# A change to a kernel

A Trainium2 kernel in raw Bass. Each change is traced through the code before it is run; then its result is given, and at the end why.

## The inputs

From the reference program:

~~~python
kernel_name = 'mk_rec_standalone_d1_rec_r8_07e430'
~~~

The reference program's inputs, by name, type and shape:

~~~text
r_dense_x: float32 [2048, 13]
r_sparse_idx: int32 [2048, 26, 4]
L0_rec_emb_tables: float32 [26, 12500, 64]
L0_rec_bot_W0: float32 [512, 13]
L0_rec_bot_b0: float32 [512]
L0_rec_bot_W1: float32 [256, 512]
L0_rec_bot_b1: float32 [256]
L0_rec_bot_W2: float32 [64, 256]
L0_rec_bot_b2: float32 [64]
L0_rec_top_W0: float32 [512, 415]
L0_rec_top_b0: float32 [512]
L0_rec_top_W1: float32 [256, 512]
L0_rec_top_b1: float32 [256]
L0_rec_top_W2: float32 [1, 256]
L0_rec_top_b2: float32 [1]
~~~

## The kernel

This version passes the check below. Lines that stand in the diff are not repeated here, as marked.

~~~python
from contextlib import ExitStack
# ... lines 2 to 33 stand in the diff
        def ps(name, shape):
# ... lines 35 to 85 stand in the diff
        bot2_relu = sem("bot2_relu")
        bot3_done = sem("bot3_done")
        x_ready = sem("x_ready")
        z_done = sem("z_done")
        z_copied_act = sem("z_copied_act")
        z_copied_dve = sem("z_copied_dve")
        top1_done = sem("top1_done")
        top1_relu = sem("top1_relu")
        top2_done = sem("top2_done")
# ... lines 95 to 150 stand in the diff
            act.dma_start(bb2_sb[:, :], bb2).then_inc(bot_loaded, 16)
            act.dma_start(tw0x_sb[0:dim, :], tw0x).then_inc(top_loaded, 16)
            act.dma_start(tw0x_sb[dim:dim + 1, :], tb0.rearrange("(a n) -> a n", a=1)).then_inc(top_loaded, 16)
            act.dma_start(tw0z_sb[:, :, :], tw0z).then_inc(top_loaded, 16)
            act.dma_start(tw1_sb[:, :, :], tw1).then_inc(top_loaded, 16)
# ... lines 156 to 304 stand in the diff
    import numpy as np
    import concourse.bacc as bacc
# ... lines 307 to 313 stand in the diff
        return w.T.reshape(w.shape[1] // P, P, w.shape[0]).transpose(1, 0, 2)
    def by_partition(b):
        return np.asarray(b).reshape(-1, P).T
    top_w0 = np.asarray(L0_rec_top_W0)
    top_w0z = np.zeros((P, -(-vectors // 4), top_w0.shape[0]), top_w0.dtype)
# ... lines 319 to 325 stand in the diff
        "bb0": np.asarray(L0_rec_bot_b0),
        "bw1": transposed(L0_rec_bot_W1),
        "bb1": by_partition(L0_rec_bot_b1),
        "bw2": transposed(L0_rec_bot_W2),
        "bb2": np.asarray(L0_rec_bot_b2).reshape(-1, 1),
        "tw0x": top_w0[:, :dim].T,
        "tw0z": top_w0z,
        "tb0": np.asarray(L0_rec_top_b0),
        "tw1": transposed(L0_rec_top_W1),
        "tb1": by_partition(L0_rec_top_b1),
        "tw2": transposed(L0_rec_top_W2),
        "tb2": np.asarray(L0_rec_top_b2),
    }
    arrays = {f"in_{name}": np.ascontiguousarray(a) for name, a in arrays.items()}
    nc = bacc.Bacc("TRN2", target_bir_lowering=False, num_devices=1)
    args = [nc.dram_tensor(name, a.shape, mybir.dt.from_np(a.dtype), kind="ExternalInput").ap() for name, a in arrays.items()]
    out = nc.dram_tensor("out_y", (samples, 1), F32, kind="ExternalOutput").ap()
    dlrm_kernel(nc, *args, out)
    return run_bass_kernel_spmd(nc, [arrays], core_ids=[0]).results[0]["out_y"]
~~~

## The check

Each version is built for the chip and then run in the instruction-level simulator with its race detector on. The run must end, and the outputs must be finite and agree with the reference within bounds. A version can fail by a data race, a semaphore race, a deadlock, NaN or inf, wrong values, a read of memory that it has not written, or a refusal by the build. The simulator fills memory that was never written with NaN and refuses most reads of bytes that still belong to an earlier tile. The race detector takes semaphore waits and drains, with what follows from them, as order. Queue order serves between TensorE's matmuls and transposes, except in the row-tile case below; on another engine it does not order a compute instruction's write after an earlier compute instruction's read, whatever the distance. It also counts as data races, when nothing orders them, two engines on one PSUM bank and 32-partition quadrant, reads included; two matmuls from different row tiles of one tiling mode into one bank and quadrant; and two Pool instructions in which different Q7 cores both read or both write the same 16 partitions, the cores being counted from each operand's start partition. A wait on an engine's compute instruction covers its earlier compute instructions. Most reads of SBUF or PSUM bytes last written under another tensor's name are refused, padding included.

## Change 1, to the kernel above

~~~diff
--- before.py
+++ after.py
@@ -2,32 +2,49 @@
 import concourse.bass as bass
 from concourse import mybir
 F32 = mybir.dt.float32
+BF16 = mybir.dt.bfloat16
 I32 = mybir.dt.int32
 ALU = mybir.AluOpType
 ACT = mybir.ActivationFunctionType
+AX = mybir.AxisListType
 P = 128
 Q = 32
 ACT_SAMPLES, DVE_SAMPLES = (0, 1), (2, 3)
 def dlrm_kernel(nc, dense, sparse_idx, emb, bw0, bb0, bw1, bb1, bw2, bb2, tw0x, tw0z, tb0, tw1, tb1, tw2, tb2, out):
-    dense_in, steps, lanes = dense.shape
+    dense_in, groups, lanes = dense.shape
     samples, tables, lookups = sparse_idx.shape
     rows_per_table = emb.shape[1]
     dim = emb.shape[2]
-    assert lanes == Q and lookups * lanes == P and steps * lanes == samples
+    assert lanes == P and groups * lanes == samples
     vectors = tables + 1
-    pairs = tables // 2
-    assert 2 * dim == P and tables % 2 == 0 and vectors <= Q
+    assert 2 * dim == P and vectors <= Q
     h1, h2 = bw0.shape[1], bw1.shape[2]
     t1, t2 = tw0x.shape[1], tw1.shape[2]
     kb1, kb2, kt1, kt2 = h1 // P, h2 // P, t1 // P, t2 // P
-    ring = 4
-    groups = steps // ring
-    wide = ring * lanes
+    assert kb1 == kt1 == 4 and kb2 == kt2 == 2
     column_sets = -(-vectors // 4)
-    quads = lanes // 4
+    fetched_tables = tables - 1
+    kept = tables - 1
+    pairs = -(-fetched_tables // 2)
+    assert fetched_tables == 2 * pairs - 1 and pairs == 13
+    quads = [range(0, 4), range(4, 8), range(8, 12), range(12, 13)]
+    ids_a, ids_b = 7, pairs - 7
+    turns = 8
+    fours = lanes // turns // 4
+    chunk_rows = 125
+    chunks = rows_per_table // chunk_rows
+    assert chunk_rows * chunks == rows_per_table
+    batch = 5
+    batches = chunks // batch
+    ring = 5
+    early = 4
+    assert batches == 4 * ring == early + 2 * 8
+    pieces = 4
+    piece = chunks // pieces
     emb_rows = emb.rearrange("t r d -> (t r) d")
-    idx_by_lane = sparse_idx.rearrange("(p u) t l -> p (u t l)", u=steps)
-    per_step = tables * lookups
+    kept_rows = emb[kept].rearrange("(p c) d -> p c d", c=chunks)
+    idx_by_lane = sparse_idx.rearrange("(p g) t l -> p (g t l)", g=groups)
+    per_group = tables * lookups
     with ExitStack() as ctx:
         def sb(name, shape, dt=F32):
             return ctx.enter_context(nc.sbuf_tensor(name, shape, dt))
@@ -35,51 +52,64 @@
             return ctx.enter_context(nc.psum_tensor(name, shape, F32))
         def sem(name):
             return ctx.enter_context(nc.semaphore(name))
-        raw_idx = sb("raw_idx", [P, steps * per_step], I32)
-        row_ids = sb("row_ids", [P, ring, tables], I32)
-        table_base_int = sb("table_base_int", [P, tables], I32)
-        table_base = sb("table_base", [P, tables])
-        fetched = sb("fetched", [P, ring, tables, dim])
-        lane_sum = sb("lane_sum", [P, lanes])
-        vec = sb("vec", [dim + 1, ring, lanes, Q])
-        z = sb("z", [P, column_sets, ring, lanes])
-        dense_sb = sb("dense_sb", [dense_in + 1, steps * lanes])
+        raw_idx = sb("raw_idx", [P, groups * per_group], I32)
+        row_ids = sb("row_ids", [P, tables, lookups], I32)
+        base_int = sb("base_int", [P, tables, lookups], I32)
+        table_base = sb("table_base", [P, tables, lookups])
+        fetched = sb("fetched", [P, pairs, 2, lookups, dim])
+        sums = sb("sums", [P, pairs, 2, dim])
+        identity = sb("identity", [P, P])
+        ones = sb("ones", [P, P])
+        zeros = sb("zeros", [P, P], BF16)
+        vec = sb("vec", [dim + 1, lanes, Q])
+        z = sb("z", [P, column_sets, lanes])
+        raw_piece = sb("raw_piece", [chunk_rows, 2, piece, dim])
+        high_mid = sb("high_mid", [chunk_rows, chunks, 2 * dim], BF16)
+        low = sb("low", [chunk_rows, chunks, dim], BF16)
+        row_int = sb("row_int", [chunk_rows, chunks], I32)
+        row_of = sb("row_of", [chunk_rows, chunks])
+        onehot = sb("onehot", [chunk_rows, ring * batch, lookups * lanes], BF16)
+        spread = sb("spread", [P, lookups, lanes])
+        mid_sums = sb("mid_sums", [dim, lookups, lanes])
+        part_sums = sb("part_sums", [dim, 3, lanes])
+        high_mid_sum = sb("high_mid_sum", [dim, lanes])
+        dense_sb = sb("dense_sb", [dense_in + 1, groups * lanes])
         bw0_sb = sb("bw0_sb", [dense_in + 1, h1])
         bw1_sb = sb("bw1_sb", [P, kb1, h2])
         bb1_sb = sb("bb1_sb", [P, kb2])
         bw2_sb = sb("bw2_sb", [P, kb2, dim])
         bb2_sb = sb("bb2_sb", [dim, 1])
-        bh1 = sb("bh1", [P, kb1, wide])
-        bh2 = sb("bh2", [P, kb2, wide])
+        bh1 = sb("bh1", [P, kb1, lanes])
+        bh2 = sb("bh2", [P, kb2, lanes])
         tw0x_sb = sb("tw0x_sb", [dim + 1, t1])
         tw0z_sb = sb("tw0z_sb", [P, column_sets, t1])
         tw1_sb = sb("tw1_sb", [P, kt1, t2])
         tb1_sb = sb("tb1_sb", [P, kt2])
         tw2_sb = sb("tw2_sb", [P, kt2, 1])
         tb2_sb = sb("tb2_sb", [1, 1])
-        th1 = sb("th1", [P, kt1, wide])
-        th2 = sb("th2", [P, kt2, wide])
-        y = sb("y", [1, lanes, steps])
-        sums_ps = [ps(f"sums_ps{i}", [P, pairs, lanes]) for i in range(2)]
-        z_ps = ps("z_ps", [P, quads, P])
-        top1_ps = ps("top1_ps", [P, kt1, wide])
-        top2_ps = ps("top2_ps", [P, kt2 + 1, wide])
-        bot1_ps = ps("bot1_ps", [P, kb1, wide])
-        bot2_ps = ps("bot2_ps", [P, kb2 + 1, wide])
-        idx_first = sem("idx_first")
-        idx_rest = sem("idx_rest")
+        th1 = sb("th1", [P, kt1, lanes])
+        th2 = sb("th2", [P, kt2, lanes])
+        y = sb("y", [1, lanes, groups])
+        pair_ps = ps("pair_ps", [P, 4, lanes])
+        z_ps = [ps(f"z_ps{i}", [P, fours, P]) for i in range(2)]
+        index_ps = ps("index_ps", [P, lookups, lanes])
+        high_mid_ps = ps("high_mid_ps", [P, lookups, lanes])
+        low_ps = ps("low_ps", [P, lookups, lanes])
+        first_ps = ps("first_ps", [P, kt1, lanes])
+        rest_ps = ps("rest_ps", [P, 4, lanes])
+        idx_in = sem("idx_in")
         ones_set = sem("ones_set")
         bot_loaded = sem("bot_loaded")
         top_loaded = sem("top_loaded")
         base_made = sem("base_made")
-        sum_cleared = sem("sum_cleared")
-        sum_made = sem("sum_made")
-        vec_set = sem("vec_set")
+        rows_made = sem("rows_made")
+        identity_made = sem("identity_made")
+        consts_set = sem("consts_set")
         ids_ready = sem("ids_ready")
-        gathered = [sem(f"gathered{i}") for i in range(ring)]
-        summed = sem("summed")
-        even_copied = sem("even_copied")
-        odd_copied = sem("odd_copied")
+        gathered = [sem(f"gathered{k}") for k in range(pairs)]
+        reduced = sem("reduced")
+        quad_done = sem("quad_done")
+        quad_copied = sem("quad_copied")
         bot1_done = sem("bot1_done")
         bot1_relu = sem("bot1_relu")
         bot2_done = sem("bot2_done")
@@ -95,56 +125,78 @@
         top2_relu = sem("top2_relu")
         top3_done = sem("top3_done")
         y_ready = sem("y_ready")
+        piece_in = [sem(f"piece_in{i}") for i in range(2)]
+        high_made = sem("high_made")
+        rest_made = sem("rest_made")
+        mid_made = sem("mid_made")
+        low_made = sem("low_made")
+        spread_made = sem("spread_made")
+        index_done = sem("index_done")
+        onehot_made = sem("onehot_made")
+        onehot_used = sem("onehot_used")
+        mid_copied = sem("mid_copied")
+        parts_summed = sem("parts_summed")
+        high_mid_added = sem("high_mid_added")
+        kept_ready = sem("kept_ready")
         stored = sem("stored")
         block = ctx.enter_context(nc.Block())
-        first = ring * per_step
-        def z_from(r, q):
-            return z_ps[r * Q:(r + 1) * Q, :, r * Q + q:r * Q + 4 * column_sets:4].rearrange("p n j -> p j n")
-        def z_to(s, r, q):
-            return z[q * Q:(q + 1) * Q, :, s, r:lanes:4]
+        def z_from(turn, r, q):
+            return z_ps[turn % 2][r * Q:(r + 1) * Q, :, r * Q + q:r * Q + 4 * column_sets:4].rearrange("p n j -> p j n")
+        def z_to(turn, r, q):
+            return z[q * Q:(q + 1) * Q, :, turn * 4 * fours + r:(turn + 1) * 4 * fours:4]
         @block.sync
         def _(sp):
-            for q in range(4):
-                sp.dma_start(raw_idx[q * Q:(q + 1) * Q, 0:first], idx_by_lane[:, 0:first]).then_inc(idx_first, 16)
-            for q in range(4):
-                sp.dma_start(raw_idx[q * Q:(q + 1) * Q, first:], idx_by_lane[:, first:]).then_inc(idx_rest, 16)
+            sp.dma_start(raw_idx[:, :], idx_by_lane).then_inc(idx_in, 16)
+            for n in range(pieces):
+                if n >= 2:
+                    sp.wait_ge(low_made, n - 1)
+                sp.dma_start(raw_piece[:, n % 2, :, :], kept_rows[:, n * piece:(n + 1) * piece, :]).then_inc(piece_in[n % 2], 16)
             sp.wait_ge(y_ready, groups)
-            sp.dma_start(out.rearrange("(a n) c -> a (n c)", a=1), y.rearrange("a p u -> a (p u)")).then_inc(stored, 16)
+            sp.dma_start(out.rearrange("(a n) c -> a (n c)", a=1), y.rearrange("a p g -> a (p g)")).then_inc(stored, 16)
             sp.wait_ge(stored, 16)
         @block.gpsimd
         def _(pool):
-            pool.iota(table_base_int[:, :], pattern=[[rows_per_table, tables]], base=0, channel_multiplier=0).then_inc(base_made, 1)
+            pool.iota(base_int[:, :, :], pattern=[[rows_per_table, tables], [0, lookups]], base=0,
+                      channel_multiplier=0).then_inc(base_made, 1)
             pool.wait_ge(base_made, 1)
-            pool.tensor_copy(table_base[:, :], table_base_int[:, :]).then_inc(base_made, 1)
-            pool.memset(lane_sum[:, :], 0.0).then_inc(sum_cleared, 1)
-            pool.wait_ge(sum_cleared, 1)
-            for q in range(4):
-                part = lane_sum[q * Q:(q + 1) * Q, :]
-                pool.affine_select(out=part, in_=part, compare_op=ALU.not_equal, fill=1.0, base=0,
-                                   pattern=[[-1, lanes]], channel_multiplier=1).then_inc(sum_made, 1)
-            def gather_step(s):
-                for t in range(tables):
-                    pool.indirect_dma_start(
-                        out=fetched[:, s, t, :], out_offset=None, in_=emb_rows,
-                        in_offset=bass.IndirectOffsetOnAxis(ap=row_ids[:, s, t:t + 1], axis=0),
-                    ).then_inc(gathered[s], 16)
-            pool.wait_ge(sum_made, 4)
-            for s in range(ring):
-                pool.wait_ge(ids_ready, s + 1)
-                gather_step(s)
-            due = [pool.alloc_register("due_even"), pool.alloc_register("due_odd")]
-            pool.reg_mov(due[0], ring + 1)
+            pool.tensor_copy(table_base[:, :, :], base_int[:, :, :]).then_inc(base_made, 1)
+            pool.iota(row_int[:, :], pattern=[[1, chunks]], base=0, channel_multiplier=chunks).then_inc(rows_made, 1)
+            pool.wait_ge(rows_made, 1)
+            pool.tensor_copy(row_of[:, :], row_int[:, :]).then_inc(rows_made, 1)
+            pool.memset(identity[:, :], 0.0).then_inc(identity_made, 1)
+            pool.wait_ge(identity_made, 1)
+            pool.affine_select(out=identity[:, :], in_=identity[:, :], compare_op=ALU.not_equal, fill=1.0, base=0,
+                               pattern=[[-1, P]], channel_multiplier=1).then_inc(identity_made, 1)
+            pool.wait_ge(rows_made, 2)
+            pool.wait_ge(identity_made, 2)
+            def gather(pair_range):
+                for k in pair_range:
+                    for t in range(2 * k, min(2 * k + 2, fetched_tables)):
+                        for l in range(lookups):
+                            pool.indirect_dma_start(
+                                out=fetched[:, k, t % 2, l, :], out_offset=None, in_=emb_rows,
+                                in_offset=bass.IndirectOffsetOnAxis(ap=row_ids[:, t, l:l + 1], axis=0),
+                            ).then_inc(gathered[k], 16)
+            pool.wait_ge(ids_ready, 1)
+            gather(range(0, ids_a))
+            pool.wait_ge(ids_ready, 2)
+            gather(range(ids_a, pairs))
+            due_a = pool.alloc_register("due_a")
+            due_b = pool.alloc_register("due_b")
+            pool.reg_mov(due_a, 3)
             with pool.Fori(1, groups):
-                for s in range(ring):
-                    pool.wait_ge(ids_ready, due[s % 2])
-                    pool.reg_add(due[1 - s % 2], due[s % 2], 1)
-                    gather_step(s)
+                pool.wait_ge(ids_ready, due_a)
+                pool.reg_add(due_b, due_a, 1)
+                gather(range(0, ids_a))
+                pool.wait_ge(ids_ready, due_b)
+                pool.reg_add(due_a, due_b, 1)
+                gather(range(ids_a, pairs))
         @block.scalar
         def _(act):
             act.dma_start(bw0_sb[0:dense_in, :], bw0).then_inc(bot_loaded, 16)
             act.dma_start(bw0_sb[dense_in:dense_in + 1, :], bb0.rearrange("(a n) -> a n", a=1)).then_inc(bot_loaded, 16)
             act.wait_ge(ones_set, 1)
-            act.dma_start(dense_sb[0:dense_in, :], dense.rearrange("k u p -> k (u p)")).then_inc(bot_loaded, 16)
+            act.dma_start(dense_sb[0:dense_in, :], dense.rearrange("k g p -> k (g p)")).then_inc(bot_loaded, 16)
             act.dma_start(bw1_sb[:, :, :], bw1).then_inc(bot_loaded, 16)
             act.dma_start(bb1_sb[:, :], bb1).then_inc(bot_loaded, 16)
             act.dma_start(bw2_sb[:, :, :], bw2).then_inc(bot_loaded, 16)
@@ -156,149 +208,278 @@
             act.dma_start(tb1_sb[:, :], tb1).then_inc(top_loaded, 16)
             act.dma_start(tw2_sb[:, :, :], tw2).then_inc(top_loaded, 16)
             act.dma_start(tb2_sb[:, :], tb2.rearrange("(a n) -> a n", a=1)).then_inc(top_loaded, 16)
+            for n in range(pieces):
+                part = slice(n * piece, (n + 1) * piece)
+                act.wait_ge(piece_in[n % 2], 16 * (n // 2 + 1))
+                act.activation(high_mid[:, part, 0:dim], raw_piece[:, n % 2, :, :], ACT.Copy).then_inc(high_made, 1)
+                act.wait_ge(rest_made, n + 1)
+                act.activation(high_mid[:, part, dim:2 * dim], raw_piece[:, n % 2, :, :], ACT.Copy).then_inc(mid_made, 1)
             act.wait_ge(top_loaded, 16 * 7)
-            def step(u, s):
-                act.wait_ge(summed, u + 1)
-                act.activation(vec[0:dim, s, :, 2:vectors:2].rearrange("p b k -> p k b"),
-                               sums_ps[s % 2][dim:P, :, :], ACT.Copy).then_inc(odd_copied, 1)
-                act.wait_ge(z_done, u + 1)
-                for r in ACT_SAMPLES:
-                    for q in range(4):
-                        last = act.activation(z_to(s, r, q), z_from(r, q), ACT.Copy)
-                last.then_inc(z_copied_act, 1)
-            with act.Fori(0, groups) as g:
-                for s in range(ring):
-                    step(ring * g + s, s)
+            def copy_mid(g):
+                act.wait_ge(onehot_used, batches * g + batches)
+                act.activation(mid_sums[:, :, :], high_mid_ps[dim:P, :, :], ACT.Copy).then_inc(mid_copied, 1)
+            def group(g, build):
+                for n, quad in enumerate(quads):
+                    first, count = 2 * quad[0] + 1, len(quad)
+                    act.wait_ge(quad_done, len(quads) * g + (n + 1))
+                    last = act.activation(vec[0:dim, :, first:first + 2 * count:2].rearrange("p b k -> p k b"),
+                                          pair_ps[0:dim, 0:count, :], ACT.Copy)
+                    if count > 1:
+                        last = act.activation(vec[0:dim, :, first + 1:first + 2 * count:2].rearrange("p b k -> p k b"),
+                                              pair_ps[dim:P, 0:count, :], ACT.Copy)
+                    last.then_inc(quad_copied, 1)
+                if build:
+                    copy_mid(g + 1)
+                for turn in range(turns):
+                    act.wait_ge(z_done, turns * g + (turn + 1))
+                    for r in ACT_SAMPLES:
+                        for q in range(4):
+                            last = act.activation(z_to(turn, r, q), z_from(turn, r, q), ACT.Copy)
+                    last.then_inc(z_copied_act, 1)
                 act.wait_ge(top3_done, g + 1)
-                act.activation(y[0:1, :, bass.ds(ring * g, ring)].rearrange("a b s -> a s b"),
-                               top2_ps[0:1, kt2, :].rearrange("a (s b) -> a s b", s=ring),
+                act.activation(y[0:1, :, bass.ds(g, 1)].rearrange("a b g -> a (b g)"), rest_ps[0:1, 3, :],
                                ACT.Sigmoid, bias=tb2_sb[0:1, 0:1]).then_inc(y_ready, 1)
+            copy_mid(0)
+            with act.Fori(0, groups - 1) as g:
+                group(g, True)
+            group(groups - 1, False)
         @block.vector
         def _(dve):
             dve.memset(dense_sb[:, :], 1.0).then_inc(ones_set, 1)
-            def make_ids(column, s):
-                for l in range(lookups):
-                    part = slice(l * Q, (l + 1) * Q)
-                    picked = raw_idx[part, bass.ds(column, per_step)].rearrange("p (t l) -> p t l", l=lookups)[:, :, l]
-                    last = dve.tensor_tensor(row_ids[part, s, :], picked, table_base[part, :], ALU.add)
-                last.then_inc(ids_ready, 1)
+            def make_ids(column, half):
+                at = slice(0, 2 * ids_a) if half == 0 else slice(2 * ids_a, fetched_tables)
+                index = raw_idx[:, bass.ds(column, per_group)].rearrange("p (t l) -> p t l", l=lookups)
+                dve.tensor_tensor(row_ids[:, at, :], index[:, at, :], table_base[:, at, :], ALU.add).then_inc(ids_ready, 1)
+            def spread_indices(column):
+                index = raw_idx[:, bass.ds(column, per_group)].rearrange("p (t l) -> p l t", l=lookups)[:, :, kept:kept + 1]
+                dve.tensor_tensor(spread[:, :, :], index.to_broadcast([P, lookups, lanes]),
+                                  identity[:, :].unsqueeze(1).to_broadcast([P, lookups, lanes]),
+                                  ALU.mult).then_inc(spread_made, 1)
+            def make_onehot(n):
+                for k in range(batch):
+                    c = n * batch + k
+                    last = dve.tensor_scalar(onehot[:, n % ring * batch + k, :],
+                                             index_ps[0:chunk_rows, :, :].rearrange("p l b -> p (l b)"),
+                                             row_of[:, c:c + 1], None, ALU.is_equal)
+                last.then_inc(onehot_made, 1)
+            def reduce(g, k, next_column):
+                tables_here = min(2, fetched_tables - 2 * k)
+                dve.wait_ge(gathered[k], 16 * lookups * tables_here * (g + 1))
+                dve.tensor_reduce(sums[:, k, 0:tables_here, :],
+                                  fetched[:, k, 0:tables_here, :, :].rearrange("p t l d -> p t d l"),
+                                  AX.X, ALU.add).then_inc(reduced, 1)
+                if next_column is not None and k == ids_a - 1:
+                    make_ids(next_column, 0)
+                if next_column is not None and k == pairs - 1:
+                    make_ids(next_column, 1)
+            def add_parts(g):
+                dve.wait_ge(mid_copied, g + 1)
+                for n, rows in enumerate((high_mid_ps[0:dim, :, :], mid_sums[:, :, :], low_ps[0:dim, :, :])):
+                    last = dve.tensor_reduce(part_sums[:, n, :], rows.rearrange("p l b -> p b l"), AX.X, ALU.add)
+                last.then_inc(parts_summed, 1)
+                dve.wait_ge(parts_summed, g + 1)
+                dve.tensor_tensor(high_mid_sum[:, :], part_sums[:, 0, :], part_sums[:, 1, :], ALU.add).then_inc(high_mid_added, 1)
+                dve.wait_ge(high_mid_added, g + 1)
+                dve.tensor_tensor(vec[0:dim, :, 1 + kept], high_mid_sum[:, :], part_sums[:, 2, :], ALU.add).then_inc(kept_ready, 1)
+            def relus_bottom(g):
+                dve.wait_ge(bot1_done, g + 1)
+                dve.tensor_scalar(bh1[:, :, :], first_ps[:, :, :], 0.0, None, ALU.max).then_inc(bot1_relu, 1)
+                dve.wait_ge(bot2_done, g + 1)
+                for m in range(kb2):
+                    last = dve.tensor_scalar(bh2[:, m, :], rest_ps[:, m, :], bb1_sb[:, m:m + 1], 0.0, ALU.add, ALU.max)
+                last.then_inc(bot2_relu, 1)
+                dve.wait_ge(bot3_done, g + 1)
+                dve.tensor_scalar(vec[0:dim, :, 0], rest_ps[0:dim, 2, :], bb2_sb[:, 0:1], 0.0, ALU.add,
+                                  ALU.max).then_inc(x_ready, 1)
+            def relus_top(g):
+                dve.wait_ge(top1_done, g + 1)
+                dve.tensor_scalar(th1[:, :, :], first_ps[:, :, :], 0.0, None, ALU.max).then_inc(top1_relu, 1)
+                dve.wait_ge(top2_done, g + 1)
+                for m in range(kt2):
+                    last = dve.tensor_scalar(th2[:, m, :], rest_ps[:, m, :], tb1_sb[:, m:m + 1], 0.0, ALU.add, ALU.max)
+                last.then_inc(top2_relu, 1)
+            def group(g, reduced_before, build, prepare):
+                next_column = (g + 1) * per_group if build else None
+                for k in range(reduced_before, 4):
+                    reduce(g, k, next_column)
+                for k in range(4, 12):
+                    if build:
+                        for n in range(early + 2 * (k - 4), early + 2 * (k - 4) + 2):
+                            dve.wait_ge(onehot_used, batches * g + (batches + n - ring + 1))
+                            make_onehot(n)
+                    if k >= reduced_before:
+                        reduce(g, k, next_column)
+                if prepare:
+                    spread_indices((g + 2) * per_group)
+                reduce(g, pairs - 1, next_column)
+                for turn in range(turns):
+                    dve.wait_ge(z_done, turns * g + (turn + 1))
+                    for r in DVE_SAMPLES:
+                        for q in range(4):
+                            last = dve.tensor_copy(z_to(turn, r, q), z_from(turn, r, q))
+                    last.then_inc(z_copied_dve, 1)
+                if build:
+                    add_parts(g + 1)
+                if prepare:
+                    dve.wait_ge(index_done, g + 3)
+                    for n in range(early):
+                        dve.wait_ge(onehot_used, batches * g + (2 * batches + n - ring + 1))
+                        make_onehot(n)
+                relus_top(g)
+                if build:
+                    relus_bottom(g + 1)
             dve.wait_ge(base_made, 2)
-            dve.wait_ge(idx_first, 16 * 4)
-            for s in range(ring):
-                make_ids(s * per_step, s)
-            dve.memset(vec[0:dim, :, :, vectors:Q], 0.0)
-            dve.memset(vec[dim:dim + 1, :, :, 0], 1.0).then_inc(vec_set, 1)
+            dve.wait_ge(idx_in, 16)
+            make_ids(0, 0)
+            make_ids(0, 1)
+            dve.memset(ones[:, :], 1.0)
+            dve.memset(zeros[:, :], 0.0)
+            dve.memset(vec[0:dim, :, vectors:Q], 0.0)
+            dve.memset(vec[dim:dim + 1, :, 0], 1.0).then_inc(consts_set, 1)
+            dve.wait_ge(identity_made, 2)
+            spread_indices(0)
             dve.wait_ge(bot_loaded, 16 * 7)
             dve.wait_ge(top_loaded, 16 * 7)
-            dve.wait_ge(idx_rest, 16 * 4)
-            def relus_bottom(g):
-                dve.wait_ge(bot1_done, g + 1)
-                dve.tensor_scalar(bh1[:, :, :], bot1_ps[:, :, :], 0.0, None, ALU.max).then_inc(bot1_relu, 1)
-                dve.wait_ge(bot2_done, g + 1)
-                for m in range(kb2):
-                    last = dve.tensor_scalar(bh2[:, m, :], bot2_ps[:, m, :], bb1_sb[:, m:m + 1], 0.0, ALU.add, ALU.max)
-                last.then_inc(bot2_relu, 1)
-                dve.wait_ge(bot3_done, g + 1)
-                dve.tensor_scalar(vec[0:dim, :, :, 0], bot2_ps[0:dim, kb2, :].rearrange("p (s b) -> p s b", s=ring),
-                                  bb2_sb[:, 0:1], 0.0, ALU.add, ALU.max).then_inc(x_ready, 1)
-            def step(u, s, next_column):
-                dve.wait_ge(summed, u + 1)
-                dve.tensor_copy(vec[0:dim, s, :, 1:vectors:2].rearrange("p b k -> p k b"),
-                                sums_ps[s % 2][0:dim, :, :]).then_inc(even_copied, 1)
-                if next_column is not None:
-                    make_ids(next_column, s)
-                dve.wait_ge(z_done, u + 1)
-                for r in DVE_SAMPLES:
-                    for q in range(4):
-                        last = dve.tensor_copy(z_to(s, r, q), z_from(r, q))
-                last.then_inc(z_copied_dve, 1)
-            def relus_top(g):
-                dve.wait_ge(top1_done, g + 1)
-                dve.tensor_scalar(th1[:, :, :], top1_ps[:, :, :], 0.0, None, ALU.max).then_inc(top1_relu, 1)
-                dve.wait_ge(top2_done, g + 1)
-                for m in range(kt2):
-                    last = dve.tensor_scalar(th2[:, m, :], top2_ps[:, m, :], tb1_sb[:, m:m + 1], 0.0, ALU.add, ALU.max)
-                last.then_inc(top2_relu, 1)
-            with dve.Fori(0, groups - 1) as g:
-                relus_bottom(g)
-                for s in range(ring):
-                    u = ring * g + s
-                    step(u, s, (u + ring) * per_step)
-                relus_top(g)
-            relus_bottom(groups - 1)
-            for s in range(ring):
-                step(steps - ring + s, s, None)
-            relus_top(groups - 1)
+            relus_bottom(0)
+            for n in range(pieces):
+                part = slice(n * piece, (n + 1) * piece)
+                raw = raw_piece[:, n % 2, :, :]
+                dve.wait_ge(high_made, n + 1)
+                dve.tensor_tensor(raw, raw, high_mid[:, part, 0:dim], ALU.subtract).then_inc(rest_made, 1)
+                dve.wait_ge(mid_made, n + 1)
+                dve.tensor_tensor(low[:, part, :], raw, high_mid[:, part, dim:2 * dim], ALU.subtract).then_inc(low_made, 1)
+            dve.wait_ge(rows_made, 2)
+            dve.wait_ge(index_done, 1)
+            for n in range(batches):
+                if n >= ring:
+                    dve.wait_ge(onehot_used, n - ring + 1)
+                make_onehot(n)
+                if n % 2 == 1 and n >= batches - 16:
+                    reduce(0, (n - (batches - 16)) // 2, per_group)
+            spread_indices(per_group)
+            add_parts(0)
+            dve.wait_ge(index_done, 2)
+            for n in range(early):
+                dve.wait_ge(onehot_used, batches + n - ring + 1)
+                make_onehot(n)
+            group(0, 8, True, True)
+            with dve.Fori(1, groups - 2) as g:
+                group(g, 0, True, True)
+            group(groups - 2, 0, True, False)
+            group(groups - 1, 0, False, False)
         @block.tensor
         def _(pe):
-            def bottom(g, column):
+            def bottom(g):
                 for m in range(kb1):
-                    last = pe.matmul(bot1_ps[:, m, :], bw0_sb[:, m * P:(m + 1) * P], dense_sb[:, bass.ds(column, wide)],
+                    last = pe.matmul(first_ps[:, m, :], bw0_sb[:, m * P:(m + 1) * P], dense_sb[:, bass.ds(g * lanes, lanes)],
                                      start=True, stop=True)
                 last.then_inc(bot1_done, 1)
                 pe.wait_ge(bot1_relu, g + 1)
                 for m in range(kb2):
                     for k in range(kb1):
-                        last = pe.matmul(bot2_ps[:, m, :], bw1_sb[:, k, m * P:(m + 1) * P], bh1[:, k, :],
+                        last = pe.matmul(rest_ps[:, m, :], bw1_sb[:, k, m * P:(m + 1) * P], bh1[:, k, :],
                                          start=(k == 0), stop=(k == kb1 - 1))
                 last.then_inc(bot2_done, 1)
                 pe.wait_ge(bot2_relu, g + 1)
                 for k in range(kb2):
-                    last = pe.matmul(bot2_ps[0:dim, kb2, :], bw2_sb[:, k, :], bh2[:, k, :],
+                    last = pe.matmul(rest_ps[0:dim, 2, :], bw2_sb[:, k, :], bh2[:, k, :],
                                      start=(k == 0), stop=(k == kb2 - 1))
                 last.then_inc(bot3_done, 1)
-            def step(g, u, s):
-                pe.wait_ge(gathered[s], 16 * tables * (g + 1))
-                for k in range(pairs):
-                    last = pe.matmul(sums_ps[s % 2][:, k, :],
-                                     fetched[:, s, 2 * k:2 * k + 2, :].rearrange("p t d -> p (t d)"),
-                                     lane_sum[:, :], start=True, stop=True)
-                last.then_inc(summed, 1)
-                if s == 0:
-                    pe.wait_ge(x_ready, g + 1)
-                else:
-                    pe.wait_ge(z_copied_act, u)
-                    pe.wait_ge(z_copied_dve, u)
-                pe.wait_ge(even_copied, u + 1)
-                pe.wait_ge(odd_copied, u + 1)
-                for n in range(quads):
-                    four = vec[0:dim, s, 4 * n:4 * n + 4, :]
-                    last = pe.matmul(z_ps[:, n, :].rearrange("p (b j) -> p b j", b=4)[:, :, 0:4 * column_sets],
-                                     four.rearrange("p b i -> p (b i)"), four[:, :, 0:4 * column_sets],
-                                     start=True, stop=True)
-                last.then_inc(z_done, 1)
+            def broadcast_indices(g):
+                pe.wait_ge(spread_made, g + 1)
+                pe.matmul(index_ps[:, :, :].rearrange("p l b -> p (l b)"), ones[:, :],
+                          spread[:, :, :].rearrange("p l b -> p (l b)"), start=True, stop=True).then_inc(index_done, 1)
+            high_mid_out = high_mid_ps[:, :, :].rearrange("p l b -> p (l b)")
+            low_out = low_ps[0:dim, :, :].rearrange("p l b -> p (l b)")
+            both = ((high_mid, high_mid_out), (low, low_out))
+            def add_batch(first_chunk, slot, opens, closes):
+                for k in range(batch):
+                    for weights, rows in both:
+                        w = weights[:, bass.ds(first_chunk + k, 1), :].rearrange("p c d -> p (c d)")
+                        last = pe.matmul(rows, w, onehot[:, slot * batch + k, :],
+                                         start=(opens and k == 0), stop=(closes and k == batch - 1))
+                last.then_inc(onehot_used, 1)
+            def add_round(n, made, opens=False, closes=False):
+                for slot in range(ring):
+                    pe.wait_ge(onehot_made, made + (slot + 1))
+                    add_batch((n * ring + slot) * batch, slot, opens and slot == 0, closes and slot == ring - 1)
+            def transposes(g, n):
+                if n > 0:
+                    pe.wait_ge(quad_copied, len(quads) * g + n)
+                for k in quads[n]:
+                    pe.wait_ge(reduced, pairs * g + (k + 1))
+                    width = P if k < pairs - 1 else dim
+                    last = pe.matmul(pair_ps[0:width, k - quads[n][0], :],
+                                     sums[:, k, 0:width // dim, :].rearrange("p t d -> p (t d)"),
+                                     identity[:, :], start=True, stop=True)
+                last.then_inc(quad_done, 1)
+            def gram(g):
+                pe.wait_ge(x_ready, g + 1)
+                pe.wait_ge(kept_ready, g + 1)
+                pe.wait_ge(quad_copied, len(quads) * (g + 1))
+                for turn in range(turns):
+                    if turn >= 2:
+                        pe.wait_ge(z_copied_act, turns * g + (turn - 1))
+                        pe.wait_ge(z_copied_dve, turns * g + (turn - 1))
+                    for n in range(fours):
+                        b = 4 * (turn * fours + n)
+                        four = vec[0:dim, b:b + 4, :]
+                        last = pe.matmul(z_ps[turn % 2][:, n, :].rearrange("p (b j) -> p b j", b=4)[:, :, 0:4 * column_sets],
+                                         four.rearrange("p b i -> p (b i)"), four[:, :, 0:4 * column_sets],
+                                         start=True, stop=True)
+                    last.then_inc(z_done, 1)
             def top(g):
-                pe.wait_ge(z_copied_act, ring * g + ring)
-                pe.wait_ge(z_copied_dve, ring * g + ring)
+                pe.wait_ge(z_copied_act, turns * (g + 1))
+                pe.wait_ge(z_copied_dve, turns * (g + 1))
                 for m in range(kt1):
-                    pe.matmul(top1_ps[:, m, :], tw0x_sb[:, m * P:(m + 1) * P],
-                              vec[:, :, :, 0].rearrange("d s b -> d (s b)"), start=True, stop=False)
+                    pe.matmul(first_ps[:, m, :], tw0x_sb[:, m * P:(m + 1) * P], vec[:, :, 0], start=True, stop=False)
                     for c in range(column_sets):
-                        last = pe.matmul(top1_ps[:, m, :], tw0z_sb[:, c, m * P:(m + 1) * P],
-                                         z[:, c, :, :].rearrange("p s b -> p (s b)"),
+                        last = pe.matmul(first_ps[:, m, :], tw0z_sb[:, c, m * P:(m + 1) * P], z[:, c, :],
                                          start=False, stop=(c == column_sets - 1))
                 last.then_inc(top1_done, 1)
                 pe.wait_ge(top1_relu, g + 1)
                 for m in range(kt2):
                     for k in range(kt1):
-                        last = pe.matmul(top2_ps[:, m, :], tw1_sb[:, k, m * P:(m + 1) * P], th1[:, k, :],
+                        last = pe.matmul(rest_ps[:, m, :], tw1_sb[:, k, m * P:(m + 1) * P], th1[:, k, :],
                                          start=(k == 0), stop=(k == kt1 - 1))
                 last.then_inc(top2_done, 1)
                 pe.wait_ge(top2_relu, g + 1)
                 for k in range(kt2):
-                    last = pe.matmul(top2_ps[0:1, kt2, :], tw2_sb[:, k, :], th2[:, k, :],
+                    last = pe.matmul(rest_ps[0:1, 3, :], tw2_sb[:, k, :], th2[:, k, :],
                                      start=(k == 0), stop=(k == kt2 - 1))
                 last.then_inc(top3_done, 1)
+            def group(g, build, prepare):
+                transposes(g, 0)
+                if build:
+                    pe.wait_ge(kept_ready, g + 1)
+                    add_round(0, batches * g + batches, opens=True)
+                    add_round(1, batches * g + (batches + ring))
+                transposes(g, 1)
+                if build:
+                    add_round(2, batches * g + (batches + 2 * ring))
+                    add_round(3, batches * g + (batches + 3 * ring), closes=True)
+                transposes(g, 2)
+                transposes(g, 3)
+                if prepare:
+                    broadcast_indices(g + 2)
+                gram(g)
+                top(g)
+                if build:
+                    bottom(g + 1)
             pe.wait_ge(bot_loaded, 16 * 7)
             pe.wait_ge(ones_set, 1)
             pe.wait_ge(top_loaded, 16 * 7)
-            pe.wait_ge(sum_made, 4)
-            pe.wait_ge(vec_set, 1)
-            with pe.Fori(0, groups) as g:
-                bottom(g, g * wide)
-                for s in range(ring):
-                    step(g, ring * g + s, s)
-                top(g)
+            pe.wait_ge(identity_made, 2)
+            pe.wait_ge(consts_set, 1)
+            broadcast_indices(0)
+            bottom(0)
+            for n in range(batches // ring):
+                add_round(n, n * ring, opens=(n == 0), closes=(n == batches // ring - 1))
+            broadcast_indices(1)
+            with pe.Fori(0, groups - 2) as g:
+                group(g, True, True)
+            group(groups - 2, True, False)
+            group(groups - 1, False, False)
 def kernel(r_dense_x, r_sparse_idx, L0_rec_emb_tables, L0_rec_bot_W0, L0_rec_bot_b0, L0_rec_bot_W1, L0_rec_bot_b1,
            L0_rec_bot_W2, L0_rec_bot_b2, L0_rec_top_W0, L0_rec_top_b0, L0_rec_top_W1, L0_rec_top_b1, L0_rec_top_W2,
            L0_rec_top_b2):
@@ -307,7 +488,7 @@
     from concourse.bass_utils import run_bass_kernel_spmd
     samples, tables, _ = r_sparse_idx.shape
     dim = L0_rec_emb_tables.shape[2]
-    steps = samples // Q
+    groups = samples // P
     vectors = tables + 1
     def transposed(w):
         w = np.asarray(w)
@@ -319,7 +500,7 @@
     i, j = np.tril_indices(vectors, k=-1)
     top_w0z[Q * (j % 4) + i, j // 4, :] = top_w0[:, dim:].T
     arrays = {
-        "dense": np.asarray(r_dense_x).reshape(Q, steps, -1).transpose(2, 1, 0),
+        "dense": np.asarray(r_dense_x).reshape(P, groups, -1).transpose(2, 1, 0),
         "sparse_idx": np.asarray(r_sparse_idx),
         "emb": np.asarray(L0_rec_emb_tables),
         "bw0": np.asarray(L0_rec_bot_W0).T,
~~~

### Trace

1. Hunks in order.
- Constants: `lanes == P`; `pairs == 13` gives `fetched_tables` 25, `tables` 26, `kept` 25, `vectors` 27, `column_sets` 7, `fours` 4, `batches` 20, `chunks` 100, `piece` 25, `dim` 64.
- Buffers: new SBUF tensors `sums`, `identity`, `ones`, `raw_piece`, `high_mid`, `low`, `onehot`, `spread`, `mid_sums`, `part_sums`; eight PSUM tensors; thirteen `gathered` semaphores.
- More semaphores; sync loads `raw_idx` and four pieces of the kept table; Pool gathers by pair.
- ACT splits the table, copies `pair_ps`, `z_ps`, `high_mid_ps`; DVE builds one-hots and reduces; PE accumulates one-hot matmuls and transposes `sums`.
- Host: `groups`, reshape of `dense`.

2. Space. The old assert `lookups * lanes == P` with lanes 32 gives `lookups` 4. Each PSUM tensor is [128, 4, 128] fp32 = 2048 B; count 1+2+1+1+1+1+1 = 8 banks, an exact fit. SBUF bytes per partition: `fetched` 26624, `sums` 6656, `vec` 16384, `z` 3584, `raw_piece` 12800, `high_mid` 25600, `low` 12800, `onehot` 25600, `spread` 2048, `mid_sums` 2048, `part_sums` 1536, `tw0z_sb` 14336, `bw0_sb`, `bh1`, `th1`, `tw0x_sb` 2048 each, `bw1_sb`, `tw1_sb` 4096 each, small ones about 7000: about 173 KB. `raw_idx` and `dense_sb` add 416+512 B per group, with room for some 40 groups.

3. Table split, `raw_piece`. Piece 0: DMA, `piece_in[0]` 16; ACT reads raw, `high_made` 1; DVE waits, subtracts in place, `rest_made` 1; ACT waits, `mid_made` 1; DVE waits, `low_made` 1. DVE's second read of raw follows its own write through `rest_made` and `mid_made`. Piece 2 overwrites slot 0 after `sp.wait_ge(low_made, n - 1)` = 1; piece 3 waits for 2, slot 1. ACT waits 16·(n//2+1) = 32 for both. Each slot has one DMA in flight. Closed.

4. Does PE read `low` and `high_mid` after they are made? `add_round` waits only on `onehot_made`. The first `make_onehot(0)` follows the four `low` subtractions on DVE, and a wait on an engine's compute instruction covers its earlier compute instructions. The last subtraction waited `mid_made` 4, covering ACT's writes. Ordered.

5. One-hot ring. Batch n writes slot n % 5 after `onehot_used` ≥ n−4. In `group(0)`: n = 4 waits 20+4−5+1 = 20, global batch 24 reuses batch 19's slot, done at count 20. n = 19 waits 35, global batch 39 reuses 34. Early batches in the group: 40+n−4 = 36..39. PE's wait `made + slot + 1` is the global batch number plus one. Counts agree.

6. `index_ps`. `broadcast_indices(1)` waits `spread_made` 2; `spread_indices(per_group)` follows all twenty `make_onehot` reads on DVE, so those reads are covered. In `group(g)` the spread for g+2 follows batch 19 of g+1 likewise. The rewrite of `spread` follows PE's read, because `dve.wait_ge(index_done, ...)` precedes it.

7. `high_mid_ps` bank, ACT against DVE. `copy_mid` reads partitions 64..127, `add_parts` reads 0..63, and first waits `mid_copied`. That wait carries `onehot_used` 20(g+1), so PE's writes to `high_mid_ps` and `low_ps` are complete. The next opening matmul waits `kept_ready` g+1. `mid_sums` rewrite: ACT waits `onehot_used` of the next group, which followed `kept_ready`. `part_sums` and `high_mid_sum` rewrites follow through `mid_copied` by the same chain. No gap.

8. `row_ids` and `fetched`. `make_ids(next, 0)` follows `reduce(k=6)`; waits on `gathered[0..6]` show that the half's gathers finished reading ids. `ids_ready` covers the earlier reduces, so Pool's next gathers into `fetched` are ordered. Pair 12 has one table: 16·4·1 per group, matching four DMAs. Can group g+1's increments meet group g's wait? They issue only after `ids_ready`, which follows the wait. Group 0: prologue n = 5,7,…,19 gives k = 0..7, and `group(0, 8, ...)` does 8..12, so `reduced` counts in k order. `due_a` 3, `due_b` 4, then 5: DVE makes 2 + 2(groups−1) increments, as Pool needs.

9. `sums`, write after PE's read. `reduce(g+1, k)` follows `dve.wait_ge(z_done, ...)` of group g, and `gram(g)` follows all `transposes(g, ·)` on PE. Ordered. Pair 12 uses width 64, so `sums[:, 12, 1]` is never read.

10. `pair_ps` and `vec`. `transposes(g, 0)` has no `quad_copied` wait, but `gram(g−1)` waited 4g. Quad 0: first 1, columns 1,3,5,7 and 2,4,6,8; quad 3: first 25, slice 25:27:2 is column 25. Column 26 comes from `add_parts`, column 0 from `relus_bottom`, 27 from the memset. ACT's `vec` writes for g+1 follow `quad_done`, after `gram(g)`. `add_parts(g+1)` writes column 26 after `z_done` 8(g+1); `top(g)` reads only column 0, including row 64 set before `consts_set`. All written before read.

11. `z_ps`. ACT reads quadrants 0,1, DVE 2,3. Turn ≥ 2 waits copies 8g+turn−1, the turn two back on the same bank. Turns 0,1 are covered by `top(g−1)`'s waits. Sample index turn·16+4n+r matches `z_to`.

12. `rest_ps`, one bank now shared. ACT's sigmoid reads `rest_ps[0:1, 3, :]`, quadrant 0, after `act.wait_ge(top3_done, g + 1)`. PE next runs `bottom(g + 1)`: writes `first_ps`, waits `bot1_relu`, then writes `rest_ps[:, m, :]`, all four quadrants of that bank. Is the sigmoid ordered before that write? `bot1_relu` comes from DVE after `bot1_done`; it carries nothing from ACT later than `mid_copied` g+2, which precedes the sigmoid in ACT's stream. `y_ready` is waited only by `sp.wait_ge(y_ready, groups)`. DVE's reads of `rest_ps[:, m, :]` in `relus_bottom(g + 1)` are equally unordered against it. The Trainium skill, PSUM — Partial Sum Buffer, states that two engines on one bank and quadrant collide even at disjoint columns. In the old code `bot2_ps` and `top2_ps` were separate, and the next `top2_ps` write followed `z_copied_act`. First occurrence: g = 0, since `build` is true. This is an unordered pair.

13. Written bits in shared banks: groups in `first_ps` and `rest_ps` open and close one after another, so a `start=True` clears no open group.

14. Deadlock in group 0: PE `transposes(0,0)` needs `reduced` 4 (prologue); rounds need batches 20..39, of which DVE makes 24..39 interleaved; `transposes(0,1)` needs `reduced` 8, already made; `index_done` 3 precedes `gram`. No cycle found.

15. Legality. `tensor_scalar` with one PSUM input and an SBUF pointer scalar is allowed; bf16 matmul outputs 512 columns, one bank. On the builder's handling of broadcast operands and partition-shifted ACT copies to `mid_sums`, the Trainium skill does not say; the shifted copy resembles `odd_copied`.

16. Weighing. No build refusal follows from the printed lines. Values are exact in one-hot form with a three-part bf16 split. The missing order in step 12 holds on every schedule and is met at the end of group 0. The forecast is a data race on the `rest_ps` bank between ACT's sigmoid and PE's `bottom(1)` writes.

Verdict before the run: it fails with a data race (chance of passing: 14 in 100).

### Result

The version failed with a data race.

~~~text
PsumBankConflict: PSUM bank conflict (core 0): PE WRITE(rest_ps) and the earlier Activation READ(rest_ps) both use PSUM bank 7, partitions 0-31, and nothing orders them: the earlier instruction is Activation instruction #96 and engine PE is only synchronized with Activation instructions through #95.
Prior Instruction I-854 : ACT Activation out=[dt.float32@y_set:R[Activation_tmp_852][[2048, 1], [16, 128]]] in=[dt.float32@rest_ps_set+384:[[512, 1], [1, 128]], dt.float32@tb2_sb_set:[[1, 1], [1, 1]], 1, 0] func=ActivationFunctionType.Sigmoid  update:S[y_ready]++1
Current Instruction I-2741 :  PE Matmult wait:S[bot1_relu]>=R[PE_tmp_2738] out=[dt.float32@rest_ps_set:[[512, 128], [1, 128]]] in=[dt.float32@bh1_set:[[512, 128], [1, 128]], dt.float32@bw1_sb_set:[[1024, 128], [1, 128]]] start_tensor_calc=True stop_tensor_calc=False tile_size=(128, 128) tile_position=(0, 0) 
~~~

## Trying a fix

Step 12 found this fault: I-854 is ACT's Sigmoid on `rest_ps[0:1, 3, :]`, and I-2741 is PE's `bottom(g + 1)` write after `bot1_relu`. PE reaches only ACT #95, while the read is #96. PE must wait for the Sigmoid's own `y_ready` count, g + 1.

~~~diff
--- before.py
+++ after.py
@@ -466,4 +466,5 @@
                 top(g)
                 if build:
+                    pe.wait_ge(y_ready, g + 1)
                     bottom(g + 1)
             pe.wait_ge(bot_loaded, 16 * 7)
~~~

After `top(g)` the Sigmoid of group g adds the count g + 1, so PE's next `rest_ps` write follows its read, and DVE's bottom reads follow through `bot2_done`. The Sigmoid needs only `top3_done`, already issued, so no cycle arises. The next `y_ready` increment needs a later `top3_done`, hence comes after this wait. A recount of the other shared banks found no gap. A fault first reached in later groups remains the risk. Chance of passing: 88 in 100.

The patched version passed the check.

The pass confirms that the wait on `y_ready` closes the pair and that no further fault stops the check; the patched version was not run on a chip. The patch cures the fault. It gives up one permitted overlap: the `first_ps` matmuls of `bottom(g + 1)` now follow the sigmoid too, although they touch another bank. The wait could stand after `bot1_relu`, skipped for `bottom(0)`, which follows no sigmoid.

## Why change 1 failed

The Trainium skill, PSUM — Partial Sum Buffer, gives the rule: two engines on one bank and 32-partition quadrant need an order, even at disjoint columns. In the old kernel the bottom layers wrote `bot2_ps`, which ACT never read, and the next `top2_ps` write followed `z_copied_act` from copies issued after the sigmoid. On a chip an overlap raises `PSUM_COLLISION` and can corrupt the read.

The trace in hindsight. Step 12 decided it, with the right pair. Its words "nothing from ACT later than `mid_copied` g+2" are false: PE had waited `z_copied_act` 8(g+1), later in ACT's stream; the sigmoid stays uncovered. Its second pair, DVE's `relus_bottom` reads against the sigmoid, was real; the patched version orders it through `y_ready` and `bot2_done`. Step 2's "room for some 40 groups" is false: `y` adds 512 B per group, making 1440 B, so about 27. The message's `y` step of 16 gives `groups` 16, settling the space. Step 15's doubts on broadcast operands and shifted copies rested on the builder; the build accepted them. Step 2 took `lookups` from the removed assert.

To carry over. When two PSUM tensors are merged into one bank, list every engine that touches each quadrant of it, the final small read included. Before another engine next touches that quadrant, find a wait that covers each such access, even where the columns differ. It may be on the access's own semaphore or on that of a later compute instruction of the same engine, as `z_copied_act` was in the old kernel.
